# A change to a kernel

A Trainium2 kernel in Tile. Each change is traced through the code before it is run; then its result is given, and at the end why.

## The inputs

From the reference program:

~~~python
kernel_name = 'mk_decoder_preln_d1_seqx_r8_5a46d4'
~~~

The reference program's inputs, by name, type and shape:

~~~text
x: float32 [32, 128, 128]
ctx_1024: float32 [32, 128, 128]
L0_attn_W_attn: float32 [384, 128]
L0_attn_b_attn: float32 [384]
L0_attn_W_proj: float32 [128, 128]
L0_attn_b_proj: float32 [128]
L0_xattn_Wk: float32 [128, 128]
L0_xattn_Wv: float32 [128, 128]
L0_xattn_bv: float32 [128]
L0_xattn_Wq: float32 [128, 128]
L0_xattn_bq: float32 [128]
L0_xattn_Wo: float32 [128, 128]
L0_xattn_bo: float32 [128]
L0_ffn_router_w: float32 [8, 128]
L0_ffn_w_gate: float32 [8, 128, 256]
L0_ffn_w_up: float32 [8, 128, 256]
L0_ffn_w_down: float32 [8, 256, 128]
L0_ffn_sw_gate: float32 [128, 256]
L0_ffn_sw_up: float32 [128, 256]
L0_ffn_sw_down: float32 [256, 128]
L0_ffn_gate_w: float32 [1, 128]
~~~

## The kernel

This version passes the check below. Parts that the changes do not touch are left out, as marked.

~~~python
from contextlib import ExitStack
import concourse.bass as bass
import concourse.tile as tile
from concourse import mybir
from concourse.masks import make_identity
from concourse._compat import with_exitstack
FP = mybir.dt.float32
AF = mybir.ActivationFunctionType
ALU = mybir.AluOpType
AX = mybir.AxisListType
P = 128
NB = 4
NH = 16
HD = 8
NE = 8
FF = 256
EPS = 1e-5
TOP = 2
CAP = 30 * 128
GROUPS = ((0, 7), (7, 8))
STAGES = {1: 8, 2: 8, 3: 8, 4: 8, 5: 8, 6: 24, 7: 16}
MOST = 24
# ... lines 23 to 28 stand in the diff
WID = 320
S_BUFS = 3
SHARED = tuple(8 * c + 28 for c in range(8))
EXPERTS = {c: (8 * c + 21, 1.0) for c in range(1, 6)}
EXPERTS[6], EXPERTS[7] = (68, 0.5), (80, 0.5)
DENSE = 3
MIXED = 0,2
NORMS = {"a": 0, "x": 2, "f": 2}
URGE = 1
class Plan:
    LATE = {"pe": 0.3, "dve": 0.15, "act": 0.25, "pool": 0.2, "sp": 2.0}
    def __init__(self):
        self.items = []
        self.writers, self.readers = {}, {}
        self.before = {}
        self.pools = {}
        self.t = {}
    def own(self, key, tile_):
# ... lines 47 to 49 left out
    def add(self, engine, cost, rank, fn, r=(), w=(), late=None, claims=()):
        n = len(self.items)
        after = set()
        for key in r:
            after.update(self.writers.get(key, ()))
        for key in w:
            after.update(self.readers.get(key, ()))
        for key in w:
            if key in r or self.readers.get(key):
                self.before[key] = self.writers.get(key, []) + self.readers.get(key, [])
                self.writers[key] = []
                self.readers[key] = []
            after.update(self.before.get(key, ()))
            self.writers.setdefault(key, []).append(n)
        for key in r:
            if key not in w:
                self.readers.setdefault(key, []).append(n)
        late = self.LATE[engine] if late is None else late
        keys = tuple(sorted(set(r) | set(w) | set(claims), key=str))
        place, rank = rank if isinstance(rank, tuple) else (rank, rank)
        self.items.append((engine, cost, rank, fn, after, keys, late, place))
    def emit(self, look=0.25, ahead=12):
# ... lines 72 to 81 left out
        at = [0.0] * len(items)
# ... lines 83 to 89 left out
        out, behind = set(), 0
        while ready:
            best = {}
            while by_rank[behind] in out:
                behind += 1
            until = items[by_rank[behind]][7] + ahead
            for n in ready:
                engine, cost, rank, fn, after, keys, late, place = items[n]
                t = max(at[n], free.get(engine, 0.0))
                ok = place <= until
# ... lines 100 to 109 left out
                if ok:
                    best.setdefault(engine, []).append((t, rank, n))
            assert best, ("no item can begin", sorted((items[n][2], items[n][5]) for n in ready))
            picks = []
            for engine, c in best.items():
                first = min(c)[0]
                t, rank, n = min(
                    (x for x in c if x[0] <= first + look), key=lambda x: (x[1], x[2])
# ... lines 118 to 129 left out
            end = t + cost
            free[engine] = end
            done = end + late
# ... lines 133 to 137 left out
            for m in then[n]:
                at[m] = max(at[m], done)
# ... lines 140 to 146 left out
def kernel_body(
    ctx: ExitStack,
    tc: tile.TileContext,
    x: bass.AP,
    ctxT: bass.AP,
    wqkvT: bass.AP,
    b_attn: bass.AP,
    wprojT: bass.AP,
    b_proj: bass.AP,
    wk: bass.AP,
    wv: bass.AP,
    bv: bass.AP,
    wq: bass.AP,
    bq: bass.AP,
    woT: bass.AP,
    bo: bass.AP,
    rwT: bass.AP,
    w_all: bass.AP,
    w_down: bass.AP,
    sw_gate: bass.AP,
    sw_up: bass.AP,
    sw_down: bass.AP,
    rope_q: bass.AP,
    rope_k: bass.AP,
    perm: bass.AP,
    causal: bass.AP,
    rank: bass.AP,
    part: bass.AP,
    tri: bass.AP,
    ids: bass.AP,
# ... lines 177 to 182 stand in the diff
    nc = tc.nc
    B = x.shape[0]
    NCH = B // NB
    TC = NB * P
    PSUM = bass.MemoryType.PSUM
    const = ctx.enter_context(tc.tile_pool(name="const", bufs=1))
    keep = ctx.enter_context(tc.tile_pool(name="keep", bufs=1))
    xs = []
    for c in range(NCH):
        xs.append(keep.tile([P, NB, P], FP, tag=f"x{c}", name=f"x{c}"))
    gate_all = keep.tile([P, NCH, NB], FP, tag="gate", name="gate_all")
    def load_chunk(c, engine=nc.sync, lo=0, hi=NB):
        engine.dma_start(
            out=xs[c][:, lo:hi], in_=x[c * NB + lo : c * NB + hi].rearrange("b t d -> t b d")
        )
    def load(shape, src, name, engine=None, dtype=FP):
        t = const.tile(shape, dtype, tag=name, name=name)
        (engine or nc.sync).dma_start(out=t, in_=src)
        return t
    plan = Plan()
    T = plan.t
    I32 = mybir.dt.int32
    U32 = mybir.dt.uint32
    def due(rank, name, shape, src, dtype=FP):
        t = const.tile(shape, dtype, tag=name, name=name)
        plan.own(name, t)
        plan.add("sp", 0.4, rank, lambda: nc.sync.dma_start(out=t, in_=src), w=[name])
        return t
# ... lines 211 to 215 left out
    rq_sb = load([P, 4, 4, QB], rope_q, "ropeq", nc.scalar)
    causal_sb = load([P, QB], causal, "causal", nc.scalar)
    for c in range(NCH):
        plan.own(("x", c), xs[c])
        if c:
            plan.add("sp", 0.4, 8 * c - 14, lambda c=c: load_chunk(c), w=[("x", c)])
    perm_sb = due(-7, "perm", [P, P], perm)
    wproj_sb = due(-7, "wproj", [P, P], wprojT)
    bproj_sb = due(-7, "bproj", [P, P], b_proj.partition_broadcast(P))
    wk_sb = due(-6, "wk", [P, P], wk)
    wq_sb = due(-6, "wq", [P, P], wq)
    bq_col = due(-6, "bqcol", [P, 1], bq.rearrange("(p o) -> p o", o=1))
    wv_sb = due(-5, "wv", [P, P], wv)
    wo_sb = due(-5, "wo", [P, P], woT)
    bvx_col = due(-5, "bvxcol", [P, 1], bv.rearrange("(p o) -> p o", o=1))
    bo_sb = due(-5, "bo", [P, P], bo.partition_broadcast(P))
    rw_sb = due(-1, "rw", [P, NE + 1], rwT)
    rank_sb = due(-1, "rank", [P, NE], rank.partition_broadcast(P))
# ... lines 234 to 239 stand in the diff
    wgu_sb = const.tile([P, 1, 2, FF], FP, tag="wgu", name="wgu_sb")
    wd_sb = const.tile([P, NE + 1, 2, P], FP, tag="wd", name="wd_sb")
    plan.own("sw", wgu_sb)
    plan.own("ew", wgu_sb)
    def load_shared():
        nc.sync.dma_start(out=wgu_sb[:, 0, 0, :], in_=sw_gate)
        nc.sync.dma_start(out=wgu_sb[:, 0, 1, :], in_=sw_up)
        nc.sync.dma_start(
            out=wd_sb[:, NE], in_=sw_down.rearrange("(k p) d -> p k d", p=P)
        )
    plan.add("sp", 1.2, 4, load_shared, w=["sw"])
    def load_experts():
        nc.sync.dma_start(
            out=wd_sb[:, :NE], in_=w_down.rearrange("e (k p) d -> p e k d", p=P)
        )
    plan.add("sp", 1.2, 14, load_experts, w=["ew"])
    dram = ctx.enter_context(tc.tile_pool(name="dram", bufs=1, space=bass.MemoryType.DRAM))
    rows_d, res_d = [], []
    for f in range(len(GROUPS)):
        rows_d.append(
            dram.tile([NE * CAP + P, ROW], FP, tag=f"rows{f}", name=f"rows_d{f}")
        )
        res_d.append(dram.tile([NOWHERE, P], FP, tag=f"res{f}", name=f"res_d{f}"))
        plan.own(("rows", f), rows_d[f])
# ... lines 264 to 272 left out
    nc.scalar.activation(warm, warm, AF.Exp)
# ... lines 274 to 283 left out
    for n in range(3):
        prs.append(keep.tile([P, 2, WID], FP, tag=f"pr{n}", name=f"pr{n}"))
    rank_b = rank_sb.unsqueeze(1).to_broadcast([P, NB, NE])
    def rows(t):
        return t.unsqueeze(1).to_broadcast([P, NB, P])
# ... lines 289 to 304 left out
    for n in range(3):
        plan.own(("pr", n), prs[n])
    def tiles(pool, tag, bufs, shape, home=None):
        home = home or tag
        def of(*at):
            key = (tag, *at)
# ... lines 311 to 316 left out
        return of
# ... lines 318 to 325 left out
    k_pm = tiles(ps_m, "pm", 8 - 2 * S_BUFS, [P, TC])
# ... lines 327 to 341 left out
    k_vo = tiles(wp, "vo", 2, [P, NB, P])
# ... lines 343 to 350 left out
    def rows4(t):
        return t if len(t.shape) == 3 else t.rearrange("p (b k) -> p b k", b=NB)
# ... lines 353 to 356 left out
    def folded(col, col_key, w_key, b_key, nm, rank):
        t, pm = held([P, P], f"bias_{nm}"), k_pm("fold", nm)
        plan.add(
            "pe", 0.4, rank,
            lambda: nc.tensor.matmul(
                T[pm][:, 0:P], col.to_broadcast([P, P]), T[w_key], start=True, stop=True
            ),
            r=[*col_key, w_key], w=[pm],
        )
        plan.add(
            "dve", 0.25, rank,
            lambda: nc.vector.tensor_tensor(t, T[pm][:, 0:P], T[b_key], ALU.add),
            r=[pm, b_key], w=[f"bias_{nm}"],
# ... lines 370 to 372 left out
    box_sb = folded(bvx_col, ["bvxcol"], "wo", "bo", "o", 1)
    wqk_sb, wvo_sb = held([P, P], "wqk"), held([P, P], "wvo")
    bqk_col = held([P, 1], "bqk")
    SCALE = float(P) ** -0.5
# ... lines 377 to 380 left out
    def scaled_q():
        nc.vector.tensor_scalar(wqk_sb, T[pm_q][:, 0:P], SCALE, None, ALU.mult)
        nc.vector.tensor_scalar(bqk_col, T[pm_q][:, P : P + 1], SCALE, None, ALU.mult)
# ... lines 384 to 394 left out
    def layernorm(nm, c, rank, xn=None, at=None):
# ... lines 396 to 398 left out
        at = at or (lambda: T[xn])
        def stats():
            for i in range(NB):
                nc.vector.bn_stats(T[st][:, i, :], xs[c][:, i, :])
# ... lines 403 to 407 left out
        def shift():
            nc.vector.scalar_tensor_tensor(
                T[mr], T[mv][:, :, 0], -1.0, T[rs], ALU.mult, ALU.mult
            )
        def scaled():
            for i in range(m):
                nc.scalar.activation(
                    at()[:, i, :], xs[c][:, i, :], AF.Identity,
                    bias=T[mr][:, i : i + 1], scale=T[rs][:, i : i + 1],
                )
        def wide(t):
            return t.unsqueeze(2).to_broadcast([P, NB - m, P])
        def centred():
            nc.gpsimd.tensor_tensor(
                at()[:, m:], xs[c][:, m:], wide(T[mv][:, m:, 0]), ALU.subtract
            )
        def stretched():
            nc.gpsimd.tensor_tensor(at()[:, m:], at()[:, m:], wide(T[rs][:, m:]), ALU.mult)
# ... lines 426 to 435 left out
    def transposed(src, dst, nm, c, rank, at=None):
        pm = k_pm(nm, c)
        at = at or (lambda: T[src])
        def turn():
            for i in range(NB):
                nc.tensor.transpose(T[pm][:, i * P : (i + 1) * P], at()[:, i, :], ident)
        plan.add("pe", 0.66, rank, turn, r=[src], w=[pm], claims=[dst])
        plan.add("act", 0.62, rank, lambda: nc.scalar.copy(T[dst], T[pm]), r=[pm], w=[dst])
    def product(lhsT, rhs, nm, c, rank, *dst, also=()):
        pm = k_pm(nm, c)
        plan.add(
            "pe", 1.1, rank,
            lambda: nc.tensor.matmul(T[pm], lhsT, T[rhs], start=True, stop=True),
            r=[rhs, *also], w=[pm], claims=dst,
        )
        return pm
    def tokens(lhsT, rhs, nm, c, rank, *dst, also=()):
        pm = k_pm(nm, c)
        def go():
            for i in range(NB):
                t = slice(i * P, (i + 1) * P)
                nc.tensor.matmul(T[pm][:, t], T[lhsT][:, t], rhs, start=True, stop=True)
        plan.add("pe", 1.1, rank, go, r=[lhsT, *also], w=[pm], claims=dst)
        return pm
# ... lines 460 to 465 left out
    def first_part(part, lo, hi, rank, xn, xnT, qT):
        n, nm = hi - lo, f"a{part}"
        st, mv, rs, mr = k_st(nm), k_mv(nm), k_rs(nm), k_mr(nm)
        def stats():
            for i in range(n):
                nc.vector.bn_stats(T[st][:, i, :], xs[0][:, lo + i, :])
# ... lines 472 to 476 left out
        def shift():
            nc.vector.scalar_tensor_tensor(
                T[mr][:, 0:n], T[mv][:, 0:n, 0], -1.0, T[rs][:, 0:n], ALU.mult, ALU.mult
            )
        def scaled():
            for i in range(n):
                nc.scalar.activation(
                    T[xn][:, i, :], xs[0][:, lo + i, :], AF.Identity,
                    bias=T[mr][:, i : i + 1], scale=T[rs][:, i : i + 1],
                )
        plan.add("dve", 0.06 + 0.34 * n, rank, stats, r=[("x0", part)], w=[st, mv])
        plan.add("pool", 1.27, rank, root, r=[mv], w=[rs])
        plan.add("dve", 0.18, rank, shift, r=[mv, rs], w=[mr])
        plan.add("act", 0.53 * n, rank, scaled, r=[rs, mr, ("x0", part)], w=[xn, ("xn0", part)])
# ... lines 491 to 503 left out
        def spread():
            for g in range(4):
                t = slice(QB * g, QB * g + QB)
                nc.vector.scalar_tensor_tensor(
                    T["kz", 0][t, g, lo * P : hi * P].rearrange("p (b t) -> p b t", b=n),
                    T[pk][t, 0 : n * P].rearrange("p (b t) -> p b t", b=n), b_col[t, 1:2],
                    rk_sb[t].unsqueeze(1).to_broadcast([QB, n, P]), ALU.add, ALU.mult,
                )
        plan.add("pe", 0.06 + 0.14 * n, rank + 0.1, turn, r=[xn], w=[pt], claims=[xnT])
        plan.add(
            "act", 0.2 + 0.11 * n, rank + 0.1,
            lambda: nc.scalar.copy(T[xnT][:, 0 : n * P], T[pt][:, 0 : n * P]), r=[pt], w=[xnT],
        )
        plan.add("pe", 0.1 + 0.24 * n, rank + 0.2, queries, r=[xnT], w=[pq], claims=[qT])
# ... lines 518 to 526 left out
        plan.add("dve", 0.5 + 0.62 * n, rank + 0.3, spread, r=[pk], w=[("kz", 0), ("kz0", part)])
        return xnT, qT
    def first_qkv(rank):
        plan.own(("kz0", 0), None)
        small = (held3("xn_0", 1, P), held3("xnT_0", P), held3("qT_0", P))
        large = (k_xn("a", 0), k_xnT("a", 0), k_qT(0))
        parts = [
            (0, 1, *first_part(0, 0, 1, rank, *small)),
            (1, NB, *first_part(1, 1, NB, rank + 1, *large)),
        ]
        plan.add(
            "pool", 1.27, rank + 6,
            lambda: nc.gpsimd.tensor_tensor(xs[0], xs[0], rows(bp_sb), ALU.add),
# ... lines 540 to 542 left out
        for b in range(NB):
# ... lines 544 to 546 left out
            def widen(b=b - lo, qe=qe, qT=qT):
                nc.gpsimd.tensor_tensor(
                    T[qe],
                    two(T[qT])[:, b * P : (b + 1) * P]
                    .rearrange("p (i q) -> p i q", i=4).unsqueeze(2)
                    .to_broadcast([P, 4, 4, QB]),
                    rq_sb,
                    ALU.mult,
                )
            plan.add("pool", 1.26, rank + 0.4 + b, widen, r=[qT], w=[qe])
        v, pv = k_v(0), k_pm("v", 0)
        def go():
            for i in range(NB):
                lo, _, xnT, _ = parts[int(i >= 1)]
                nc.tensor.matmul(
                    T[pv][:, i * P : (i + 1) * P], T[xnT][:, (i - lo) * P : (i - lo + 1) * P],
                    wqkv_sb[:, 2 * P : 3 * P], start=True, stop=True,
                )
        plan.add("pe", 1.1, rank + 2.4, go, r=[parts[0][2], parts[1][2]], w=[pv], claims=[v])
        plan.add(
            "act", 0.62, rank + 2.4,
            lambda: nc.scalar.copy(T[v].rearrange("p b g j d -> p (b g j d)"), T[pv]),
            r=[pv], w=[v],
# ... lines 570 to 572 left out
    def placed(c, v, rank):
        vb = ("vbd", c % 2)
        cleared = [("clear", *vb)] if c == 1 else []
        for kb in range(4):
            for j in range(4):
                def place(kb=kb, j=j):
# ... lines 579 to 582 left out
                plan.add("pool", 0.3, rank + 4, place, r=[v, *cleared], w=[vb])
        return vb
    def self_qkv(c, rank):
# ... lines 586 to 588 left out
        plan.add(
            "pool", 1.27, rank + 3,
            lambda: nc.gpsimd.tensor_tensor(xs[c], xs[c], rows(bp_sb), ALU.add),
# ... lines 592 to 605 left out
        for b in range(NB):
            qe = k_qe(c, b)
            qes.append(qe)
            def widen(b=b, qe=qe):
                nc.gpsimd.tensor_tensor(
                    T[qe],
                    T[qT][:, b].rearrange("p (i q) -> p i q", i=4).unsqueeze(2)
                    .to_broadcast([P, 4, 4, QB]),
                    rq_sb,
                    ALU.mult,
# ... lines 616 to 620 left out
        plan.add(
            "dve", 0.8, rank + 2.2,
            lambda: nc.vector.scalar_tensor_tensor(
                T[kT], T[pk].rearrange("p (b t) -> p b t", b=NB), b_col[:, 1:2],
                rows(rk_sb), ALU.add, ALU.mult,
# ... lines 626 to 628 left out
        def spread():
# ... lines 630 to 634 left out
        if True:
            plan.add(
                "sp", 2.0, rank + 2.2, spread,
# ... lines 638 to 641 left out
        pv = tokens(xnT, wqkv_sb[:, 2 * P : 3 * P], "v", c, rank + 2.4, v)
        plan.add(
            "act", 0.62, rank + 2.4,
            lambda: nc.scalar.copy(T[v].rearrange("p b g j d -> p (b g j d)"), T[pv]),
            r=[pv], w=[v],
# ... lines 647 to 649 left out
    def keys(s, i, dense):
        if not dense:
            return T[s][:, :, LAY * i : LAY * i + QB * (i + 1)]
        bank, at = ((0, 160), (1, 128), (1, 32), (0, 0))[i]
        return T[s][:, bank].rearrange("p (g k) -> p g k", g=2)[:, :, at : at + QB * (i + 1)]
    def heads(c, b, h, qkv, n, first):
# ... lines 656 to 658 left out
        s, nm, pr, pT = k_s(n), k_nm(n), ("pr", n % 3), k_pT(n)
# ... lines 660 to 678 left out
        plan.add(
            "pe", 1.4 if kz else 0.95, n - URGE, scores, r=[qe, key], w=[s],
            claims=[nm, den],
        )
        def maxima():
            if kz:
                diag = T[s].rearrange("p u (g i k) -> p (u g) i k", g=2, i=4)[:, :, 1:3, QB:]
                mask = causal_sb.unsqueeze(1).unsqueeze(1).to_broadcast([P, 4, 2, QB])
            else:
                diag = T[s].rearrange("p g (i k) -> p g i k", i=4)[:, :, :, 0:QB]
                mask = causal_sb.unsqueeze(1).unsqueeze(1).to_broadcast([P, 2, 4, QB])
            nc.vector.tensor_tensor(diag, diag, mask, ALU.min)
            for i in range(4):
                nc.vector.tensor_reduce(
                    T[nm][:, :, i], keys(s, i, bool(kz)), AX.X, ALU.max, negate=True
                )
        plan.add("dve", 1.45, n - URGE, maxima, r=[s], w=[s, nm])
        def exponentials():
            for i in range(4):
                for gg in range(2):
                    e = slice(AT[i], AT[i] + QB * (i + 1))
                    nc.scalar.activation(
                        T[pr][:, gg, e], keys(s, i, bool(kz))[:, gg, :], AF.Exp, bias=T[nm][:, gg, i : i + 1],
                        accum_out=T[den][:, b, i, 2 * h + gg : 2 * h + gg + 1],
                    )
        plan.add("act", 2.6, n - URGE, exponentials, r=[s, nm], w=[pr, den])
        plan.add(
            "dve", 0.82, n + 0.5 - URGE,
            lambda: nc.vector.transpose(flat(T[pT]), flat(T[pr])),
            r=[pr], w=[pT],
# ... lines 709 to 712 left out
        pTs = (first, pT)
        def values():
            for kb, lo in ((0, 0), (0, 1), (1, 1), (2, 2), (3, 3)):
                n = 4 - lo if lo else 1
                for g in range(4):
                    a = AT[lo] + QB * kb
                    src = T[pTs[g // 2]][:, g % 2, a : a + QB]
                    if n > 1:
                        src = bass.AP(
# ... lines 722 to 732 left out
        plan.add("pe", 0.9, n + 0.6 - URGE, values, r=[*pTs, vb], w=[y], claims=[yr])
        plan.add(
            "act", 0.3, n + 0.6 - URGE, lambda: nc.scalar.copy(T[yr][:, b, :], T[y][:, 0:P]),
            r=[y], w=[yr],
        )
    def self_out(c, qkv, rank):
# ... lines 739 to 745 left out
        plan.add(
            "pool", 0.6, rank,
            lambda: nc.gpsimd.tensor_copy(
                T[rx], T[rd].unsqueeze(2).to_broadcast([P, NB * NH, HD])
# ... lines 750 to 756 left out
        pr = product(perm_sb, rt, "rd", c, rank, rT, also=["perm"])
        plan.add("act", 0.62, rank, lambda: nc.scalar.copy(T[rT], T[pr]), r=[pr], w=[rT])
        plan.add(
            "pool", 1.27, rank,
            lambda: nc.gpsimd.tensor_tensor(T[yT], flat(T[yr]), T[rT], ALU.mult),
            r=[yr, rT], w=[yT],
        )
        residual(yT, wproj_sb, "o", c, rank, "wproj")
    def residual(lhsT, w, nm, c, rank, key):
        po = tokens(lhsT, w, nm, c, rank, also=[key])
        plan.add(
            "dve", 0.68, rank,
            lambda: nc.vector.tensor_tensor(flat(xs[c]), T[po], flat(xs[c]), ALU.add),
            r=[po, ("x", c)], w=[("x", c)],
        )
    def context(c, rank):
        ct, vo = k_ct(c), k_vo(c)
        plan.add(
            "sp", 0.4, rank,
            lambda: nc.sync.dma_start(out=T[ct], in_=ctxT[:, c * TC : (c + 1) * TC]),
            w=[ct],
# ... lines 778 to 790 stand in the diff
        pq = product(wqk_sb, xnT, "xq", c, rank + 1, xq, also=["wqk"])
        plan.add(
            "act", 0.73, rank + 1,
            lambda: nc.scalar.activation(
                T[xq], T[pq], AF.Identity, bias=bqk_col, scale=1.0
            ),
            r=[pq, "bqk"], w=[xq],
        )
        s, nm, pr, den, rd = k_pm("xs", c), k_xnm(c), k_xpr(c), k_xden(c), k_xrd(c)
        def scores():
            for i in range(NB):
                t = slice(i * P, (i + 1) * P)
                nc.tensor.matmul(T[s][:, t], T[xq][:, t], T[xk][:, t], start=True, stop=True)
        plan.add("pe", 1.1, rank + 2, scores, r=[xq, xk], w=[s], claims=[nm, pr, den])
        plan.add(
            "dve", 0.68, rank + 2,
            lambda: nc.vector.tensor_reduce(T[nm], rows4(T[s]), AX.X, ALU.max, negate=True),
            r=[s], w=[nm],
        )
        def exponentials():
            for i in range(NB):
                nc.scalar.activation(
                    T[pr][:, i, :], T[s][:, i * P : (i + 1) * P], AF.Exp,
                    bias=T[nm][:, i : i + 1], accum_out=T[den][:, i : i + 1],
                )
        plan.add("act", 1.55, rank + 2, exponentials, r=[s, nm], w=[pr, den])
# ... lines 817 to 821 left out
        plan.add(
            "pool", 1.04, rank + 2,
            lambda: nc.gpsimd.tensor_tensor(
                T[pr], T[pr], T[rd].unsqueeze(2).to_broadcast([P, NB, P]), ALU.mult
            ),
            r=[pr, rd], w=[pr],
        )
        transposed(pr, xpT, "tp", c, rank + 3)
# ... lines 830 to 837 left out
        plan.add(
            "dve", 0.68, rank + 3,
            lambda: nc.vector.tensor_tensor(flat(xs[c]), T[pc], flat(xs[c]), ALU.add),
            r=[pc, ("x", c)], w=[("x", c)],
        )
    def once(inst, group):
        tc.declare_no_dep(inst.ins, group=group, reason="distinct rows")
        tc.add_to_no_dep_group(group, inst.ins)
    def scatter(dst, index, src, group, bound):
        once(
            nc.gpsimd.indirect_dma_start(
                out=dst, out_offset=bass.IndirectOffsetOnAxis(ap=index, axis=0),
                in_=src, in_offset=None, bounds_check=bound, oob_is_err=False,
            ),
            group,
        )
    k_xr = tiles(wp, "xr", 2, [P, NB, TOP, ROW])
    k_acc = tiles(sm, "acc", 2, [P, NB + 1, NE])
    all_rows = NE * CAP + P
    def route(c, rank):
        xr = k_xr(c)
        layernorm("f", c, rank, xn=xr, at=lambda: T[xr][:, :, 0, 0:P])
        transposed(
            xr, ("xn3", c), "tf", c, rank + 1, at=lambda: T[xr][:, :, 0, 0:P]
        )
        pm = k_pm("pl", c)
        def small(nm, *shape, dtype=FP):
            key = (nm, c)
            plan.tile(
                key, nm, 2,
# ... lines 868 to 882 stand in the diff
            return t.unsqueeze(1).to_broadcast([P, TOP, NB, NE])
        def logits():
            for i in range(NB):
                nc.tensor.matmul(
                    T[pm][:, i * (NE + 1) : (i + 1) * (NE + 1)],
                    T["xn3", c][:, i * P : (i + 1) * P], rw_sb, start=True, stop=True,
                )
        plan.add("pe", 1.1, rank + 1, logits, r=[("xn3", c), "rw"], w=[pm], claims=[mx, ex])
        def shifted():
# ... lines 892 to 899 stand in the diff
            r=[("gate", c)], w=[("gate", c)],
        )
        plan.add(
            "pool", 0.2, rank + 2.5,
            lambda: nc.gpsimd.tensor_scalar(
                gate_all[:, c, :], gate_all[:, c, :], 1.0, 0.25, ALU.add, ALU.mult
            ),
# ... lines 907 to 937 stand in the diff
        def sums():
# ... lines 939 to 951 stand in the diff
            o = T[pr][:, 0 : NB * NE]
            nc.tensor.matmul(
                o, tri_sb, T[any_].rearrange("p b e -> p (b e)"), start=True, stop=False
            )
            nc.tensor.matmul(
# ... lines 957 to 978 stand in the diff
            r=[("xn", c), xr], w=[("xn", c, 1)],
        )
        plan.add(
            "pool", 0.25, rank + 2,
            lambda: nc.gpsimd.tensor_copy(
                T[xr][:, :, :, ROW - 1].bitcast(I32), ids_sb[:, NB * c : NB * c + NB, :]
            ),
            r=[xr, "ids"], w=[("xn", c, 2)],
        )
        for i in range(NB):
            for k in range(TOP):
                def send(i=i, k=k):
                    scatter(
                        rows_d[half], T[index][:, k, i : i + 1], T[xr][:, i, k, :],
                        f"rows{int(half)}", all_rows - 1,
                    )
                plan.add(
                    "pool", 1.27, rank + 4, send,
                    r=[xr, index, ("xn", c, 1), ("xn", c, 2)], w=[("rows", half)], late=2.2,
                )
        return acc
    def one_tile(nm, f, shape, dtype=FP, bufs=1):
        plan.tile(
            (nm, f), nm, bufs,
            lambda: sm.tile(shape, dtype, tag=nm, name=f"{nm}_{f}", bufs=bufs),
        )
        return (nm, f)
    zero, base = held([P, NE], "zero"), held([P, NE + 1], "base")
    upto = held([P, NE + 1], "upto")
    nc.vector.memset(zero, 0.0)
    nc.vector.memset(base[:, NE : NE + 1], float(CAP * NE))
    nc.vector.memset(upto[:, 0:1], 0.0)
    def tiling(c, f, last, done, rank):
        n, end = STAGES[c], c + 1 == GROUPS[f][1]
        icnt = one_tile("icnt", c, [P, NE], I32)
        full = one_tile("full", c, [P, NE], I32)
        have, cum = one_tile("have", c, [P, NE]), one_tile("cum", c, [P, NE])
        step = one_tile("step", c, [P, NE])
        plan.tile(
            ("tcmp", c), "tcmp", 1,
            lambda: sm.tile([P, MOST, NE], FP, tag="tcmp", name=f"tcmp_{c}", bufs=1),
        )
        tcmp = ("tcmp", c)
        te, tt = one_tile("te", c, [P, MOST]), one_tile("tt", c, [P, MOST])
        ei = one_tile("ei", c, [P, MOST], I32, 2)
        oi = one_tile("oi", c, [P, MOST], I32, 2)
        taken = None if end else one_tile("done", c, [P, NE], FP, 2)
        pn = k_pm("n", c)
        plan.add(
            "pe", 0.2, rank + 2,
            lambda: nc.tensor.matmul(
                T[pn][:, 0:NE], ones_sb, T[last][:, NB, :], start=True, stop=True
            ),
# ... lines 1032 to 1039 stand in the diff
            some = T[tcmp][:, 0:n]
            nc.vector.tensor_scalar(T[full], T[icnt], 7, None, ALU.logical_shift_right)
            if done:
                nc.vector.tensor_tensor(T[have], T[full], T[done], ALU.subtract)
            else:
                nc.vector.tensor_copy(T[have], T[full])
            nc.vector.tensor_tensor_scan(T[cum], T[have], zero, 0.0, ALU.add, ALU.add)
            nc.vector.tensor_tensor(
                some, T[cum].unsqueeze(1).to_broadcast(wide),
                count_sb[:, 0, 0:n].unsqueeze(2).to_broadcast(wide), ALU.is_le,
            )
            nc.vector.tensor_reduce(T[te][:, 0:n], some, AX.X, ALU.add)
            nc.vector.tensor_scalar(T[ei][:, 0:n], T[te][:, 0:n], float(NE - 1), None, ALU.min)
            nc.vector.tensor_tensor(T[step], T[full], T[cum], ALU.subtract)
            nc.vector.scalar_tensor_tensor(
                base[:, 0:NE], T[step], float(P), first_sb, ALU.mult, ALU.add
            )
            nc.vector.tensor_tensor(T[step], base[:, 1:], base[:, 0:NE], ALU.subtract)
            nc.vector.tensor_tensor(
                some, some, T[step].unsqueeze(1).to_broadcast(wide), ALU.mult
            )
            nc.vector.tensor_reduce(T[tt][:, 0:n], some, AX.X, ALU.add)
            nc.vector.scalar_tensor_tensor(
                T[oi][:, 0:n], count_sb[:, 1, 0:n], base[:, 0:1], T[tt][:, 0:n],
                ALU.add, ALU.add,
            )
            if end:
                nc.vector.tensor_scalar(
                    T[oi][:, 0:n], T[oi][:, 0:n], float(NE * CAP), None, ALU.min
                )
            if taken:
                nc.vector.tensor_scalar(upto[:, 1:], T[cum], float(n), None, ALU.min)
                nc.vector.tensor_tensor(T[taken], upto[:, 1:], upto[:, 0:NE], ALU.subtract)
                if done:
                    nc.vector.tensor_tensor(T[taken], T[taken], T[done], ALU.add)
# ... lines 1075 to 1088 stand in the diff
                nc.vector.tensor_reduce(T[nown], T[npad], AX.X, ALU.add)
                nc.vector.tensor_tensor(T[ipad], T[nown], part_sb[:, 0:2], ALU.add)
                nc.vector.tensor_scalar(
                    T[ipad][:, 0:1], T[ipad][:, 0:1], 3, None, ALU.logical_shift_right
                )
                nc.vector.tensor_copy(T[iown], T[nown][:, 1:2])
                nc.vector.tensor_scalar(T[iown], T[iown], 7, None, ALU.bitwise_and)
                nc.vector.tensor_scalar(
                    T[nown][:, 0:1], T[iown], part_sb[:, 2:3], 8.0, ALU.add, ALU.is_ge
                )
                nc.vector.scalar_tensor_tensor(
                    T[ipad][:, 1:2], T[nown][:, 0:1], float(1 << 20), T[ipad][:, 1:2],
# ... lines 1101 to 1107 stand in the diff
            plan.add(
                "sp", 0.4, rank + 2,
                lambda: nc.sync.dma_start(
                    out=T[pad_sb].rearrange("p b k f -> p (b k) f"), in_=pad
                ),
                r=[last], w=[pad_sb],
            )
            def fill():
                scatter(
                    rows_d[f], T[ipad][:, 1:2].bitcast(U32), T[pad_sb][:, 0, 0, :],
                    f"rows{f}", all_rows - 1,
                )
                scatter(
                    rows_d[f].rearrange("(n s) f -> n (s f)", s=8),
                    T[ipad][:, 0:1].bitcast(U32),
                    T[pad_sb].rearrange("p b k f -> p (b k f)"), f"rows{f}", all_rows // 8 - 1,
                )
            plan.add(
                "pool", 2.54, rank + 5, fill, r=[ipad, pad_sb, ("spare", f)],
                w=[("rows", f)], late=2.2,
            )
        plan.add("dve", 2.7, rank + 4, table, r=[icnt, *more], w=keys + ([taken] if taken else []))
        return (ei, oi), taken
    k_h = tiles(wp, "h", 2, [P, TC])
    def swish(th, gu, out):
        g, u = gu
        nc.vector.scalar_tensor_tensor(out, th, 1.0, g, ALU.add, ALU.mult)
        nc.vector.tensor_tensor(out, out, u, ALU.mult)
    def shared(c, rank):
        hs = [k_h(c, 0), k_h(c, 1)]
        for k in range(2):
# ... lines 1139 to 1145 left out
            plan.add("pe", 2.05, rank, into, r=[("xn3", c), "sw"], w=[s], claims=[h])
# ... lines 1147 to 1164 left out
        plan.add("pe", 2.3, rank + 0.5, out_of, r=[*hs, ("gate", c)], w=[po])
        def onto():
            for i in range(NB):
                nc.vector.scalar_tensor_tensor(
                    xs[c][:, i, :], T[po][:, i * P : (i + 1) * P],
                    gate_all[:, c, i : i + 1], xs[c][:, i, :], ALU.mult, ALU.add,
                )
        plan.add("dve", 1.15, rank + 0.5, onto, r=[po, ("gate", c), ("x", c)], w=[("x", c)])
# ... lines 1173 to 1177 left out
    def registers(engine, into, tab, c, n, most):
        _, got = nc.values_load_multi_w_load_instructions(
            T[tab][0:1, n : n + 4], engines=[engine], min_val=0, max_val=most,
            skip_runtime_bounds_check_because="the table's entries are bounded by how it is made",
        )
        for k in range(4):
            into[c, n + k] = got[k]
    def experts(c, f, i, tables, rank, n):
        ei, oi = tables
        part = 0.5 * n
# ... lines 1188 to 1208 left out
        for k in range(n):
            plan.add(
                "sp", 0.55, rank - 4,
                lambda k=k: nc.sync.dma_start(
                    out=T[xt][:, k, :], in_=rows_d[f][bass.ds(from_sp[c, i + k], P), :]
                ),
                r=[("rows", f), ("sp", c, q)], w=[xt],
            )
            plan.add(
                "sp", 0.5, rank - 3,
                lambda k=k: nc.sync.dma_start(
                    out=T[ws[k]],
                    in_=w_all[bass.ds(which[c, i + k], 1)].rearrange("e p f -> p (e f)"),
# ... lines 1222 to 1228 left out
        plan.add("pe", 0.43 * part, rank - 0.5, over, r=[xt], w=[px], claims=[xe])
        plan.add(
            "act", 0.08 + 0.32 * part, rank - 0.5,
            lambda: nc.scalar.copy(T[xe][:, 0:n].rearrange("p k t -> p (k t)"), T[px][:, 0 : n * P]),
# ... lines 1233 to 1241 left out
        plan.add("pe", 2.05 * part, rank, into, r=[xe, *ws], w=[s], claims=[h])
        plan.add(
            "act", 0.1 + 0.5 * part, rank,
# ... lines 1245 to 1247 left out
        plan.add(
            "dve", 0.16 + 1.22 * part, rank,
# ... lines 1250 to 1252 left out
        def out_of():
            for k in range(n):
                for m in range(2):
                    nc.tensor.matmul(
                        T[s][:, k, FF : FF + P], T[h][:, k, m * P : (m + 1) * P],
                        wd_sb[:, bass.ds(from_pe[c, i + k], 1), m, :]
# ... lines 1259 to 1261 left out
        plan.add("pe", 1.08 * part, rank + 0.7, out_of, r=[h, ("pe", c, q), "ew"], w=[s])
        plan.add(
            "dve", 0.08 + 0.35 * part, rank + 0.7,
            lambda: nc.vector.tensor_tensor(
                T[xt][:, 0:n, 0:P], T[s][:, 0:n, FF : FF + P],
                T[xt][:, 0:n, P : P + 1].to_broadcast([P, n, P]), ALU.mult,
# ... lines 1268 to 1270 left out
        for k in range(n):
            plan.add(
                "pool", 1.27, rank + 0.7,
                lambda k=k: scatter(
                    res_d[f], T[xt][:, k, ROW - 1 : ROW].bitcast(U32), T[xt][:, k, 0:P],
# ... lines 1276 to 1279 left out
    def gather(c, rank):
        f, at = int(c >= GROUPS[1][0]), c * TC
# ... lines 1282 to 1284 left out
        for lo, hi, engine, queue in parts:
            for k, z in enumerate(zs):
                plan.add(
                    engine, 0.45, rank,
                    lambda z=z, k=k, lo=lo, hi=hi, queue=queue: queue.dma_start(
                        out=rows4(T[z])[:, lo:hi],
                        in_=res_d[f][TOP * at : TOP * (at + TC), :]
                        .rearrange("(t k b) d -> t k b d", k=TOP, b=NB)[:, k, lo:hi],
                    ),
                    r=[("res", f)], w=[(z, lo)], claims=[z], late=3.0,
                )
        for lo, hi, engine, queue in parts:
            for z in zs:
                plan.add(
                    "dve", 0.1 + 0.15 * (hi - lo), rank,
                    lambda z=z, lo=lo, hi=hi: nc.vector.tensor_tensor(
                        xs[c][:, lo:hi], xs[c][:, lo:hi], rows4(T[z])[:, lo:hi], ALU.add
                    ),
                    r=[(z, lo), ("x", c)], w=[("x", c), ("sum", c, lo)], claims=[z],
                )
            plan.add(
                engine, 0.5, rank + 0.5,
                lambda lo=lo, hi=hi, queue=queue: queue.dma_start(
                    out=out[c * NB + lo : c * NB + hi].rearrange("b t d -> t b d"),
                    in_=xs[c][:, lo:hi],
# ... lines 1310 to 1313 left out
    for c in range(NCH):
# ... lines 1315 to 1317 left out
        for b in range(NB):
            first = None
            for h in range(2):
                first = heads(c, b, h, qkv, n0 + 2 * b + h, first)
# ... lines 1322 to 1338 left out
def _constants():
    import numpy as np
    T, d = P, HD
    theta = np.float32(1.0) / np.float32(10000.0) ** (
        np.float32(2.0) * np.arange(0, d // 2, dtype=np.float32) / np.float32(d)
    )
    ang = np.arange(1, T + 1, dtype=np.float32)[:, None] * theta[None, :].astype(np.float32)
# ... lines 1346 to 1359 left out
    ).astype(np.float32)
    rank = np.arange(NE, 0, -1).astype(np.float32)
    n = np.arange(P)
    tri = (n[:, None] < n[None, :]).astype(np.float32)
    c, b = np.arange(32) // NB, np.arange(32) % NB
    ids = (
        ((c * P + n[:, None]) * TOP * NB + b)[:, :, None] + NB * np.arange(TOP)
    ).astype(np.int32)
    pad = np.zeros((P, 8, ROW), np.float32)
    pad[:, :, ROW - 1] = (NOWHERE + n[:, None]).astype(np.int32).view(np.float32)
    each = np.stack([n // 16, n // 8], axis=1)
    mine = (each[:, :, None] == np.arange(NE)).astype(np.float32)
    part = np.stack(
        [n // 16 * CAP + n % 16 * 8 + 8, np.where(n < 64, n // 8 * CAP + n % 8, 1 << 20), n % 8],
        axis=1,
    ).astype(np.float32)
    first = (CAP * np.arange(NE)).astype(np.float32)
    count = np.stack([np.arange(MOST), P * np.arange(MOST)]).astype(np.float32)
# ... lines 1378 to 1384 stand in the diff
    import concourse.bacc as bacc
    from concourse.bass_utils import run_bass_kernel_spmd as run
    a = {k: np.asarray(v) for k, v in inputs.items()}
    pre = "L0_"
    arrays = {
        "x": a["x"],
        "ctxT": a["ctx_1024"].reshape(-1, P).T,
        "wqkvT": a[pre + "attn_W_attn"].T,
        "b_attn": a[pre + "attn_b_attn"],
        "wprojT": a[pre + "attn_W_proj"].T,
        "b_proj": a[pre + "attn_b_proj"],
        "wk": a[pre + "xattn_Wk"],
        "wv": a[pre + "xattn_Wv"],
        "bv": a[pre + "xattn_bv"],
        "wq": a[pre + "xattn_Wq"],
        "bq": a[pre + "xattn_bq"],
        "woT": a[pre + "xattn_Wo"].T,
        "bo": a[pre + "xattn_bo"],
# ... lines 1403 to 1412 left out
    for name, v in arrays.items():
        v = np.ascontiguousarray(v)
        feed[f"in_{name}_dram"] = v
        args.append(
            nc.dram_tensor(
                f"in_{name}_dram", v.shape, mybir.dt.from_np(v.dtype), kind="ExternalInput"
            ).ap()
        )
    args.append(nc.dram_tensor("out_0_dram", a["x"].shape, FP, kind="ExternalOutput").ap())
# ... lines 1422 to 1425 left out
~~~

## The check

Each version is built for the chip and then run in the instruction-level simulator with its race detector on. The run must end, and the outputs must be finite and agree with the reference within bounds. A version can fail by a data race, a semaphore race, a deadlock, NaN or inf, wrong values, a read of memory that it has not written, or a refusal by the build. The simulator fills memory that was never written with NaN and refuses most reads of bytes that still belong to an earlier tile. Tile gives a tile its slot at its first write; tiles of one tag take their slots in the order in which the code first writes them, while other ready work may be reordered; a deadlock over slots is found when the kernel is built. The race detector takes semaphore waits and drains, with what follows from them, as order. Queue order serves between TensorE's matmuls and transposes, except in the row-tile case below; on another engine it does not order a compute instruction's write after an earlier compute instruction's read, whatever the distance. It also counts as data races, when nothing orders them, two engines on one PSUM bank and 32-partition quadrant, reads included; two matmuls from different row tiles of one tiling mode into one bank and quadrant; and two Pool instructions in which different Q7 cores both read or both write the same 16 partitions, the cores being counted from each operand's start partition. A wait on an engine's compute instruction covers its earlier compute instructions. Most reads of SBUF or PSUM bytes last written under another tensor's name are refused, padding included.

## Change 1, to the kernel above

~~~diff
--- before.py
+++ after.py
@@ -23,6 +23,7 @@
 NEED = {6: 23, 7: 15}
 ROW = 130
 NOWHERE = 8192
+BIG = 1.0e18
 QB = 32
 LAY = 96
 AT = (64, 0, 96, 192)
@@ -177,6 +178,7 @@
     pad: bass.AP,
     mine: bass.AP,
     first: bass.AP,
+    spread: bass.AP,
     count: bass.AP,
     out: bass.AP,
 ):
@@ -234,6 +236,7 @@
     tri_sb = due(-1, "tri", [P, P], tri)
     ids_sb = due(-1, "ids", [P, NB * NCH, TOP], ids, I32)
     first_sb = due(-1, "first", [P, NE], first.partition_broadcast(P))
+    spread_sb = due(-1, "spread", [P, NE], spread.partition_broadcast(P))
     part_sb = due(15, "part", [P, 3], part)
     mine_sb = due(15, "mine", [P, 2, NE], mine)
     count_sb = due(5, "count", [P, 2, MOST], count.partition_broadcast(P))
@@ -778,13 +781,18 @@
         )
         pv = tokens(ct, wvo_sb, "vo", c, rank + 8, vo, also=["wvo"])
         plan.add(
-            "dve", 0.69, rank + 8,
-            lambda: nc.vector.tensor_tensor(T[vo], rows4(T[pv]), rows(box_sb), ALU.add),
-            r=[pv, "bias_o"], w=[vo],
+            "act", 0.62, rank + 8,
+            lambda: nc.scalar.copy(T[vo].rearrange("p b d -> p (b d)"), T[pv]),
+            r=[pv], w=[vo],
         )
         return ct, vo
     def cross(c, rank, xk, xv):
         xn = layernorm("x", c, rank)
+        plan.add(
+            "pool", 1.27, rank + 2,
+            lambda: nc.gpsimd.tensor_tensor(xs[c], xs[c], rows(box_sb), ALU.add),
+            r=[("x", c), "bias_o"], w=[("x", c)],
+        )
         xnT = k_xnT("x", c)
         transposed(xn, xnT, "tx", c, rank + 1)
         xq = k_xq(c)
@@ -868,15 +876,12 @@
                 lambda: sm.tile([P, *shape], dtype, tag=nm, name=f"{nm}_{c}", bufs=2),
             )
             return key
-        mx, ex, sd, ri, pb = (
-            small("rmx", NB), small("rex", NB, NE), small("rsd", NB), small("rri", NB),
-            small("rpb", NB, NE),
-        )
-        rest = small("rrest", NB, NE)
+        mx, ex, sd, ri = small("rmx", NB), small("rex", NB, NE), small("rsd", NB), small("rri", NB)
+        far, rest = small("rfar", NB, NE), small("rrest", NB, NE)
         m, hit, low = small("rm", NB), small("rhit", NB, NE), small("rlow", NB)
         one, any_ = small("rone", TOP, NB, NE), small("rany", NB, NE)
-        at, got = small("rat", NB, NE), small("rgot", TOP, NB, NE)
-        place, index = small("rplace", TOP, NB), small("rindex", TOP, NB, dtype=U32)
+        wt, got = small("rwt", TOP, NB), small("rgot", TOP, NB, NE)
+        index = small("rindex", TOP, NB, dtype=U32)
         def wide(t):
             return t.unsqueeze(2).to_broadcast([P, NB, NE])
         def both(t):
@@ -892,8 +897,8 @@
             pl = T[pm][:, 0 : NB * (NE + 1)].rearrange("p (b e) -> p b e", b=NB)
             nc.vector.tensor_copy(gate_all[:, c, :], pl[:, :, NE])
             nc.vector.tensor_reduce(T[mx], pl[:, :, 0:NE], AX.X, ALU.max)
-            nc.vector.tensor_tensor(T[ex], pl[:, :, 0:NE], wide(T[mx]), ALU.subtract)
-        plan.add("dve", 0.55, rank + 1, shifted, r=[pm], w=[mx, ex, ("gate", c)])
+            nc.vector.tensor_tensor(T[far], pl[:, :, 0:NE], wide(T[mx]), ALU.subtract)
+        plan.add("dve", 0.55, rank + 1, shifted, r=[pm], w=[mx, far, ("gate", c)])
         plan.add(
             "act", 0.2, rank + 2,
             lambda: nc.scalar.activation(gate_all[:, c, :], gate_all[:, c, :], AF.Tanh, scale=0.5),
@@ -907,31 +912,31 @@
             r=[("gate", c)], w=[("gate", c)],
         )
         plan.add(
-            "act", 0.25, rank + 1, lambda: nc.scalar.activation(T[ex], T[ex], AF.Exp),
-            r=[ex], w=[ex],
-        )
-        def first_max(p, k):
-            nc.vector.tensor_reduce(T[m], p, AX.X, ALU.max)
-            nc.vector.tensor_tensor(T[hit], p, wide(T[m]), ALU.is_equal)
-            nc.vector.tensor_tensor(T[hit], T[hit], rank_b, ALU.mult)
+            "act", 0.25, rank + 1, lambda: nc.scalar.activation(T[ex], T[far], AF.Exp),
+            r=[far], w=[ex],
+        )
+        def first(p, k):
+            nc.vector.scalar_tensor_tensor(T[hit], p, BIG, rank_b, ALU.mult, ALU.add)
             nc.vector.tensor_reduce(T[low], T[hit], AX.X, ALU.max)
             nc.vector.tensor_tensor(T[one][:, k], T[hit], wide(T[low]), ALU.is_equal)
-        def best():
+        plan.add(
+            "dve", 0.62, rank + 2, lambda: first(T[far], 0), r=[far, "rank"], w=[hit, low, one]
+        )
+        def second():
+            nc.vector.scalar_tensor_tensor(
+                T[rest], T[one][:, 0], -3.0e38, T[far], ALU.mult, ALU.add
+            )
+            nc.vector.tensor_reduce(T[m], T[rest], AX.X, ALU.max)
+            nc.vector.tensor_tensor(T[rest], T[rest], wide(T[m]), ALU.subtract)
+            first(T[rest], 1)
+            nc.vector.tensor_tensor(T[any_], T[one][:, 0], T[one][:, 1], ALU.add)
+        plan.add(
+            "dve", 1.4, rank + 2, second, r=[far, one, "rank"], w=[rest, m, hit, low, one, any_],
+        )
+        def share():
             nc.vector.tensor_reduce(T[sd], T[ex], AX.X, ALU.add)
             nc.vector.reciprocal(T[ri], T[sd])
-            nc.vector.tensor_tensor(T[pb], T[ex], wide(T[ri]), ALU.mult)
-            first_max(T[pb], 0)
-        plan.add("dve", 1.4, rank + 2, best, r=[ex, "rank"], w=[sd, ri, pb, m, hit, low, one])
-        def second():
-            nc.vector.scalar_tensor_tensor(
-                T[rest], T[one][:, 0], -2.0, T[pb], ALU.mult, ALU.add
-            )
-            first_max(T[rest], 1)
-            nc.vector.tensor_tensor(T[any_], T[one][:, 0], T[one][:, 1], ALU.add)
-        plan.add(
-            "dve", 1.2, rank + 2, second, r=[pb, one],
-            w=[rest, m, hit, low, one, any_],
-        )
+        plan.add("dve", 0.35, rank + 2, share, r=[ex], w=[sd, ri])
         acc = k_acc(c)
         half = c >= GROUPS[1][0]
         prev = k_acc(c - 1) if c not in (g[0] for g in GROUPS) else None
@@ -939,13 +944,13 @@
             if prev:
                 nc.gpsimd.tensor_copy(T[acc][:, 0, :], T[prev][:, NB, :])
             else:
-                nc.gpsimd.memset(T[acc][:, 0, :], 0.0)
+                nc.gpsimd.tensor_copy(T[acc][:, 0, :], spread_sb)
             for i in range(NB):
                 nc.gpsimd.tensor_tensor(
                     T[acc][:, i + 1, :], T[acc][:, i, :], T[any_][:, i, :], ALU.add
                 )
         plan.add(
-            "pool", 1.2, rank + 2, sums, r=[any_] + ([prev] if prev else []), w=[acc]
+            "pool", 1.2, rank + 2, sums, r=[any_, "spread"] + ([prev] if prev else []), w=[acc]
         )
         pr = k_pm("pr", c)
         def ranks():
@@ -957,22 +962,21 @@
                 o, ones_sb, T[acc][:, 0:NB, :].rearrange("p b e -> p (b e)"),
                 start=False, stop=True,
             )
-        plan.add("pe", 0.5, rank + 2, ranks, r=[any_, acc, "tri"], w=[pr], claims=[at, got, place, index])
+        plan.add("pe", 0.5, rank + 2, ranks, r=[any_, acc, "tri"], w=[pr], claims=[got, wt, index])
         def weights():
-            nc.vector.scalar_tensor_tensor(T[got], T[one], 0.5, both(T[pb]), ALU.mult, ALU.mult)
-            nc.vector.tensor_reduce(
-                T[xr][:, :, :, P].rearrange("p b s -> p s b"), T[got], AX.X, ALU.add
-            )
-        plan.add("dve", 0.4, rank + 3, weights, r=[one, pb], w=[got, xr])
+            nc.vector.scalar_tensor_tensor(T[got], T[one], 0.5, both(T[ex]), ALU.mult, ALU.mult)
+            nc.vector.tensor_reduce(T[wt], T[got], AX.X, ALU.add)
+            nc.vector.tensor_tensor(
+                T[xr][:, :, :, P].rearrange("p b s -> p s b"), T[wt],
+                T[ri].unsqueeze(1).to_broadcast([P, TOP, NB]), ALU.mult,
+            )
+        plan.add("dve", 0.68, rank + 3, weights, r=[one, ex, ri], w=[got, wt, xr])
         def places():
-            nc.vector.tensor_tensor(
-                T[at], T[pr][:, 0 : NB * NE].rearrange("p (b e) -> p b e", b=NB),
-                first_sb.unsqueeze(1).to_broadcast([P, NB, NE]), ALU.add,
-            )
-            nc.vector.tensor_tensor(T[got], T[one], both(T[at]), ALU.mult)
-            nc.vector.tensor_reduce(T[place], T[got], AX.X, ALU.add)
-            nc.vector.tensor_copy(T[index], T[place])
-        plan.add("dve", 0.75, rank + 3, places, r=[pr, one, got, "first"], w=[at, got, place, index])
+            o = T[pr][:, 0 : NB * NE].rearrange("p (b e) -> p b e", b=NB)
+            nc.vector.tensor_tensor(T[got], T[one], both(o), ALU.mult)
+            with nc.allow_low_precision(reason="one of the terms is not zero, a whole number"):
+                nc.vector.tensor_reduce(T[index], T[got], AX.X, ALU.add)
+        plan.add("dve", 0.55, rank + 3, places, r=[pr, one, got], w=[got, index])
         plan.add(
             "act", 0.75, rank + 2,
             lambda: nc.scalar.copy(T[xr][:, :, 1, 0:P], T[xr][:, :, 0, 0:P]),
@@ -1032,8 +1036,9 @@
             r=[last], w=[pn], claims=[icnt],
         )
         def amount():
-            nc.vector.tensor_scalar(
-                T[icnt], T[pn][:, 0:NE], float(P - 1) if end else 0.0, None, ALU.add
+            nc.vector.scalar_tensor_tensor(
+                T[icnt], T[pn][:, 0:NE], float(P - 1) if end else 0.0, first_sb,
+                ALU.add, ALU.subtract,
             )
         def table():
             wide = [P, n, NE]
@@ -1075,14 +1080,14 @@
         more = ([done] if done else []) + ["count", "first"]
         keys = [full, have, cum, step, tcmp, te, tt, ei, oi, "base", "upto"]
         if not end:
-            plan.add("dve", 0.18, rank + 2, amount, r=[pn], w=[icnt])
+            plan.add("dve", 0.18, rank + 2, amount, r=[pn, "first"], w=[icnt])
         else:
             npad, ipad = one_tile("npad", f, [P, 2, NE]), one_tile("ipad", f, [P, 2], I32)
             nown, iown = one_tile("nown", f, [P, 2]), one_tile("iown", f, [P, 1], I32)
             ncnt = one_tile("ncnt", f, [P, NE])
             def behind():
                 amount()
-                nc.vector.tensor_copy(T[ncnt], T[pn][:, 0:NE])
+                nc.vector.tensor_tensor(T[ncnt], T[pn][:, 0:NE], first_sb, ALU.subtract)
                 nc.vector.tensor_tensor(
                     T[npad], T[ncnt].unsqueeze(1).to_broadcast([P, 2, NE]), mine_sb, ALU.mult
                 )
@@ -1101,7 +1106,7 @@
                     ALU.mult, ALU.add,
                 )
             plan.add(
-                "dve", 1.9, rank + 3.5, behind, r=[pn, "part", "mine"],
+                "dve", 1.9, rank + 3.5, behind, r=[pn, "part", "mine", "first"],
                 w=[icnt, ncnt, npad, nown, iown, ipad],
             )
             pad_sb = k_xr("pad", f)
@@ -1378,7 +1383,7 @@
     return {
         "rope_q": rope_q, "rope_k": fT, "perm": perm, "causal": causal, "rank": rank,
         "part": part, "tri": tri, "ids": ids, "pad": pad, "mine": mine,
-        "first": first, "count": count,
+        "first": first, "spread": first / P, "count": count,
     }
 def kernel(**inputs):
     import numpy as np
~~~

### Trace

1. The hunks, in order.
 - `BIG = 1.0e18` is a new scale constant.
 - A `spread` parameter is added, with `spread_sb` [128, 8] from a `due` DMA under key "spread".
 - `context`: the vo evacuation moves from DVE add to an ACT copy, PSUM `pv` to SBUF `vo`.
 - `cross`: a Pool add of `box_sb` into `xs[c]`.
 - `route` tags: `rpb`, `rat`, `rplace` go; `rfar`, `rwt` come.
 - `shifted` writes `far`; Exp goes from `far` to `ex`.
 - `first`, `second`, `share` replace `first_max`, `best`, `second`.
 - `sums` starts from `spread_sb`.
 - `weights` uses `ex`, then `ri`; `places` reads PSUM `pr` and writes U32 `index` by a reduce.
 - `amount` and `behind` subtract `first_sb`; `_constants` returns `first / P`.

2. Do the names bind correctly? The signature has `first, spread, count, out` and the dict has `"first": first, "spread": first / P, "count": count`, the same order. The nested `def spread()` functions belong to `first_part` and `self_qkv`, and the new `def first(p, k)` to `route`. None rebinds the parameter used in `due(-1, "spread", ...)`. Every use of `spread_sb` lies in `sums`, whose item carries "spread" in `r`. The bytes are DMA-written before that item.

3. Are counts and places still right? `CAP` is 3840, so `first[e]` is 3840e and `spread[e]` is 30e: 0, 30, and 210 for e = 7. The ones matmul sums 128 partitions: 128 × 30e = 3840e. For c = 0, `acc[:, 0]` is 30e, and `ranks` yields first plus the count before. For a middle c, say 3, `acc[:, 0]` copies `prev[:, NB]`, carrying the offset once. For c = 7, `GROUPS` starts a new group, so `prev` is None and the offset is set again. `pn` then holds 3840e + count, and `amount` subtracts `first_sb`, leaving the count, plus 127 at the end. `ncnt` does likewise. All values stay below 2^24, the exact range the Trainium skill's VectorE page gives. The arithmetic agrees.

4. Is `places` legal? `both(o)` is the one PSUM tensor input and `T[one]` is in SBUF; the limit in the Trainium skill's PSUM page is one PSUM tensor input per VectorE instruction. The reduce writes U32 inside `nc.allow_low_precision`, with only one nonzero integer term, so the conversion is exact. `index` [P, 2, 4] matches a reduce of [P, 2, 4, 8].

5. Is the moved bias equivalent? `exponentials` accumulates `den`, and the Pool multiply by `rd` normalises `pr`, whose rows therefore sum to one. Adding `box_sb` to every value row equals adding it once to the output. The new Pool add has `r` and `w` on `("x", c)`, so it follows the earlier layernorm readers in the plan. Tile orders the actual accesses. The ACT copy reads [128, 512] PSUM into a [128, 4, 128] view, equal counts, and its `r=[pv]` follows the matmuls.

6. Do the weights keep their value? `got = one * 0.5 * ex`, its reduce gives half of the selected exponential, and multiplication by `ri` gives half the probability. `share` writes `ri`, and `weights` lists `ri` in `r`. `wt` is [P, 2, 4], the same as the transposed `xr` slice and the broadcast `ri`. This closes.

7. Do the slots and space change badly? Two tags come and three go, so `sm` shrinks; const gains one [128, 8] tile. `far` is written by `shifted` and last read by `second`; `ex` is first written by the Exp. The claim `[mx, ex]` does not name `far`, and the lines handling claims are left out. Two slots per tag, with `far` written in chunk order on DVE, show no printed cycle.

8. Does the first selection work? `far` is logit minus maximum: 0 at the top, negative elsewhere. `hit = far * 1e18 + rank_b` gives 8 to 1 at ties of the maximum. At a gap of 1e-7 it gives about -1e11; at a gap of 10 it gives -1e19. The maximum marks the first tied expert, and everything stays finite.

9. Does the second selection stay finite? `T[rest]` takes `one * -3.0e38 + far`. At the chosen expert `one` is 1 and `far` is 0, so the value is -3.0e38, within fp32's limit of about 3.4e38. `T[m]` is the next best, for instance -0.5, and `rest - m` is still -3.0e38 after rounding. Then `first(T[rest], 1)` runs `scalar_tensor_tensor(T[hit], p, BIG, rank_b, ALU.mult, ALU.add)`. At that element the product is -3.0e38 × 1e18 = -3e56, beyond fp32. VectorE computes in fp32, as its page of the Trainium skill states, so the product is -inf, and adding a rank of 1 to 8 leaves -inf in `T[hit]`.

10. How often does that occur, and does it spread? Every token has exactly one chosen expert in `one[:, 0]`, so each of the 128 × 4 tokens of every chunk, c = 0 through c = 7, stores one -inf. The following reduce takes the max over the other experts, whose best is a finite rank. `is_equal` of -inf with it gives 0, so `one[:, 1]` is correct and `any_` is finite. The final output would be right if the run continued. The removed version used -2.0 and no large scale there, so nothing infinite was stored before.

11. Weighing: numbering, bias move, weights and operands agree with the reference, and no unordered access appeared. The one certain event is -inf written into `hit` in the first chunk's `second`, on every schedule. The values do not reach the output, so the forecast rests on an infinity on the way counting as a failure. That is expected as the first failure; a pass remains possible if only outputs are examined.

Verdict before the run: it produces NaN or inf (chance of passing: 27 in 100).

### Result

The version produced NaN or inf.

~~~text
NonfiniteError: rhit_0_1404 has 512 nonfinite elements, 12.5%
~~~

## Trying a fix

Steps 9 and 10 found this: `rhit_0_1404` is chunk 0's `hit`, and its 512 nonfinite elements are 128 × 4 tokens, one of eight experts each, hence 12.5%. The mask `-3.0e38` must shrink so that its product with `BIG` stays finite.

~~~diff
--- before.py
+++ after.py
@@ -925,5 +925,5 @@
         def second():
             nc.vector.scalar_tensor_tensor(
-                T[rest], T[one][:, 0], -3.0e38, T[far], ALU.mult, ALU.add
+                T[rest], T[one][:, 0], -BIG, T[far], ALU.mult, ALU.add
             )
             nc.vector.tensor_reduce(T[m], T[rest], AX.X, ALU.max)
~~~

The chosen expert now holds -1e18 in `rest`, and the product with `BIG` is -1e36, finite in fp32. It still lies far below every ordinary logit gap, so the second selection is unchanged. No tile, access or dependency is added. The remaining risk is a fault later in change 1 that the stop in chunk 0 hid, such as in the U32 reduce or the Pool add; the printed arithmetic shows none. Chance of passing: 87 in 100.

The patched version passed the check.

The pass confirms that with `-BIG` in the mask nothing nonfinite is left and the outputs agree; on a chip the patched version was not run. It cures the overflow, adds no order and gives up nothing of change 1; the printed code shows no second place to mend. "must shrink" is too strong: `ALU.is_equal` and a multiply by `rank_b`, as in the removed `first_max`, could keep `-3.0e38`.

## Why change 1 failed

The deciding rule is the fp32 range, about 3.4e38, with VectorE computing in fp32, as step 9 says; the result shows that the check also refuses an infinity in an intermediate tile. Before the change `first_max` compared with `ALU.is_equal` and multiplied the 0 or 1 by `rank_b`, so the mask was never scaled.

On a chip (not run) the code points to no harm: the -inf loses the max to a finite rank, and `is_equal` gives 0, so `one` and `any_` are right. Only the checker objects.

The trace in hindsight. Step 9 decided it, and step 10's count of one infinity per token agrees with the message. Step 5 misnames one shape: the ACT copy writes a [128, 512] view of the [128, 4, 128] `vo` tile, and the counts are equal as it says.

The result settles the doubt in step 11: an infinity that does not reach the output is still refused. Step 5 rests on left-out lines for `rd` and for the layernorm items, and step 7 on the left-out handling of claims. The patched version keeps those parts and passed, which supports them in that run.

To carry over. When a scaled tie-break replaces an equality test, multiply the scale by the largest magnitude each caller can pass, masked sentinels included: with `BIG`, any magnitude above about 3.4e20 overflows, and this check refuses the stored infinity even where a later max discards it.
